# A change to a kernel

A Trainium2 kernel in Tile. Each change is traced through the code before it is run; then its result is given, and at the end why.

## The inputs

From the reference program:

~~~python
kernel_name = 'mk_perceiver_d1_seqx_r4_b6d09a'
~~~

The reference program's inputs, by name, type and shape:

~~~text
x: float32 [1, 128, 512]
ctx_2048: float32 [1, 12544, 512]
L0_xattn_Wq: float32 [512, 2048]
L0_xattn_Wk: float32 [512, 2048]
L0_xattn_Wv: float32 [512, 2048]
L0_xattn_Wo: float32 [2048, 512]
L0_attn_log_decay: float32 [16]
L0_attn_Wq: float32 [512, 512]
L0_attn_Wk: float32 [512, 512]
L0_attn_Wv: float32 [512, 512]
L0_attn_Wo: float32 [512, 512]
L0_attn_Wg1: float32 [512, 32]
L0_attn_Wg2: float32 [32, 512]
L0_attn_norm_w: float32 [512]
L0_ffn_w1: float32 [2048, 512]
L0_ffn_b1: float32 [2048]
L0_ffn_ln_g: float32 [2048]
L0_ffn_ln_b: float32 [2048]
L0_ffn_w2: float32 [512, 2048]
L0_ffn_b2: float32 [512]
~~~

## The kernel

This version passes the check below.

~~~python
from contextlib import ExitStack
import concourse.bass as bass
import concourse.tile as tile
from concourse import bass_isa, mybir
from concourse.masks import make_identity
from concourse._compat import with_exitstack
F32 = mybir.dt.float32
F32R = mybir.dt.float32r
BF16 = mybir.dt.bfloat16
I32 = mybir.dt.int32
AF = mybir.ActivationFunctionType
ALU = mybir.AluOpType
AX = mybir.AxisListType
P = 128
D = 512
NC = D // P
H = 16
HD = 128
LHD = D // H
G = 4
NG = H // G
S = 12544
NP = S // (2 * P)
FF = 2048
NF = FF // P
EPS = 1e-5
MAGIC = 12582912.0
@with_exitstack
def tile_perceiver_layer(
    ctx: ExitStack,
    tc: tile.TileContext,
    x: bass.AP,
    c: bass.AP,
    cT: bass.AP,
    x_wq: bass.AP,
    x_wkT: bass.AP,
    x_wv: bass.AP,
    x_wo: bass.AP,
    log_decay: bass.AP,
    a_wq: bass.AP,
    a_wk: bass.AP,
    a_wv: bass.AP,
    a_wo: bass.AP,
    a_wg1: bass.AP,
    a_wg2: bass.AP,
    a_norm_w: bass.AP,
    w1T: bass.AP,
    b1: bass.AP,
    ln_g: bass.AP,
    ln_b: bass.AP,
    w2T: bass.AP,
    b2: bass.AP,
    out: bass.AP,
):
    nc = tc.nc
    PSUM = bass.MemoryType.PSUM
    const = ctx.enter_context(tc.tile_pool(name="const", bufs=1))
    small = ctx.enter_context(tc.tile_pool(name="small", bufs=8))
    dram = ctx.enter_context(tc.tile_pool(name="dram", bufs=1, space=bass.MemoryType.DRAM))
    x0 = const.tile([P, D], F32, name="x0")
    nc.sync.dma_start(out=x0, in_=x)
    ident = const.tile([P, P], F32, name="ident")
    make_identity(nc, ident)
    def col(name):
        return small.tile([P, 1], F32, tag="col_" + name, name=name)
    def row_rsqrt(src, mult=1.0):
        t = small.tile(list(src.shape), F32, tag="rsq", name="rsq")
        nc.vector.tensor_scalar(t, src, mult, EPS, ALU.mult, ALU.add)
        nc.scalar.activation(t, t, AF.Sqrt)
        r = small.tile(list(src.shape), F32, tag="rsr", name="rsr")
        nc.vector.reciprocal(r, t)
        return r
    def layernorm(dst, src, width):
        n = width // 512
        st = small.tile([P, n, 6], F32, tag="bn", name="bn")
        for i in range(n):
            nc.vector.bn_stats(out=st[:, i, :], in_=src[:, i * 512 : (i + 1) * 512])
        mv = small.tile([P, 2], F32, tag="mv", name="mv")
        nc.vector.bn_aggr(out=mv, in_=st)
        r = row_rsqrt(mv[:, 1:2])
        nc.vector.tensor_scalar(dst, src, mv[:, 0:1], r, ALU.subtract, ALU.mult)
    sc_d = [[dram.tile([P, 2, 1024], F32, name=f"sc{i}_{f}") for f in range(2)] for i in range(NP)]
    mb = [const.tile([P, 1024], F32, name=f"mb{f}") for f in range(2)]
    p1 = ExitStack()
    kqp = p1.enter_context(tc.tile_pool(name="kq", bufs=1))
    kqh = kqp.tile([P, NC, 4, 512], F32R, name="kqh")
    kql = kqp.tile([P, NC, 4, 512], F32R, name="kql")
    ctp = p1.enter_context(tc.tile_pool(name="ct", bufs=2))
    with tc.tile_pool(name="pro", bufs=2) as pro, tc.tile_pool(name="pro1", bufs=1) as pro1, tc.tile_pool(
        name="ps_pro", bufs=2, space=PSUM
    ) as ps_pro:
        wq_g, wk_g = [], []
        for g in range(NG):
            t = pro.tile([P, NC, 512], F32, tag="wq", name="wq")
            nc.sync.dma_start(out=t, in_=x_wq[:, g * 512 : (g + 1) * 512].rearrange("(c p) e -> p c e", p=P))
            wq_g.append(t)
            t = pro.tile([P, G, D], F32, tag="wk", name="wk")
            nc.sync.dma_start(out=t, in_=x_wkT[g * 512 : (g + 1) * 512, :].rearrange("(h p) d -> p h d", p=P))
            wk_g.append(t)
        xn = pro1.tile([P, D], F32, name="xn")
        layernorm(xn, x0, D)
        xnT = pro1.tile([P, NC, P], F32, name="xnT")
        pt = ps_pro.tile([P, NC, P], F32, tag="t", name="pt")
        for i in range(NC):
            nc.tensor.transpose(pt[:, i, :], xn[:, i * P : (i + 1) * P], ident)
        nc.vector.tensor_copy(xnT, pt)
        def project_q(g):
            pq = ps_pro.tile([P, G, P], F32, tag="q", name="pq")
            for j in range(G):
                for cc in range(NC):
                    nc.tensor.matmul(
                        pq[:, j, :],
                        lhsT=wq_g[g][:, cc, j * HD : (j + 1) * HD],
                        rhs=xnT[:, cc, :],
                        start=(cc == 0),
                        stop=(cc == NC - 1),
                    )
            qT = pro.tile([P, G, P], F32, tag="qT", name="qT")
            nc.scalar.mul(qT, pq, HD**-0.5)
            return qT
        def project_k(g, qT):
            for cc in range(NC):
                pk = ps_pro.tile([P, G, P], F32, tag="k", name="pk")
                for j in range(G):
                    nc.tensor.matmul(
                        pk[:, j, :],
                        lhsT=wk_g[g][:, j, cc * P : (cc + 1) * P],
                        rhs=qT[:, j, :],
                        start=True,
                        stop=True,
                    )
                hi = kqh[:, cc, g, :]
                nc.scalar.copy(hi, pk.rearrange("p a b -> p (a b)"))
                nc.vector.tensor_tensor(kql[:, cc, g, :], pk.rearrange("p a b -> p (a b)"), hi, ALU.subtract)
        qT = project_q(0)
        for g in range(NG):
            nxt = project_q(g + 1) if g + 1 < NG else None
            project_k(g, qT)
            qT = nxt
    sop = p1.enter_context(tc.tile_pool(name="so", bufs=3))
    mxp = p1.enter_context(tc.tile_pool(name="mx", bufs=1))
    mx = [mxp.tile([P, 1024], F32, name=f"mx{f}") for f in range(2)]
    def load_ct(i):
        raw = ctp.tile([P, 2, NC, P], F32, tag="ctr", name="ctr")
        nc.sync.dma_start(out=raw, in_=cT[i])
        hi = ctp.tile([P, 2, NC, P], F32R, tag="cth", name="cth")
        lo = ctp.tile([P, 2, NC, P], F32R, tag="ctl", name="ctl")
        nc.scalar.copy(hi, raw)
        nc.vector.tensor_tensor(lo, raw, hi, ALU.subtract)
        return hi, lo
    with tc.tile_pool(name="ps_s", bufs=4, space=PSUM) as ps_s:
        def scores(i, f, hi, lo):
            so = sop.tile([P, 2, 1024], F32, tag="so", name="so")
            for j in range(2):
                ps = ps_s.tile([P, 2, 512], F32, tag="s", name="ps")
                for b in range(2):
                    g = 2 * f + b
                    n = 0
                    for cc in range(NC):
                        for lt, rt in ((lo, kqh), (hi, kql), (hi, kqh)):
                            nc.tensor.matmul(
                                ps[:, b, :], lhsT=lt[:, j, cc, :], rhs=rt[:, cc, g, :], start=(n == 0), stop=(n == 11)
                            )
                            n += 1
                nc.scalar.copy(so[:, j, :], ps.rearrange("p a b -> p (a b)"))
            if i == 0:
                nc.vector.tensor_tensor(mx[f], so[:, 0, :], so[:, 1, :], ALU.max)
            else:
                for j in range(2):
                    nc.vector.tensor_tensor(mx[f], mx[f], so[:, j, :], ALU.max)
            nc.sync.dma_start(out=sc_d[i][f], in_=so)
        cur = load_ct(0)
        for i in range(NP):
            nxt = load_ct(i + 1) if i + 1 < NP else None
            for f in range(2):
                scores(i, f, *cur)
                if i == NP - 1:
                    nc.gpsimd.partition_all_reduce(mb[f], mx[f], P, bass_isa.ReduceOp.max)
            cur = nxt
    p1.close()
    keep = ExitStack()
    keepp = keep.enter_context(tc.tile_pool(name="keep", bufs=1, side="right"))
    uT = [keepp.tile([P, NC, 1024], F32, name=f"uT{f}") for f in range(2)]
    lsum = [keepp.tile([P, 1024], F32, name=f"lsum{f}") for f in range(2)]
    rl = [keepp.tile([P, 1024], F32, name=f"rl{f}") for f in range(2)]
    with tc.tile_pool(name="sin", bufs=3) as sinp, tc.tile_pool(name="pr", bufs=2) as prp, tc.tile_pool(
        name="cn", bufs=2
    ) as cnp, tc.tile_pool(name="ps_u", bufs=1, space=PSUM) as ps_u:
        def load_pair(i, f):
            si = sinp.tile([P, 2, 1024], F32, tag="si", name="si")
            nc.sync.dma_start(out=si, in_=sc_d[i][f])
            raw = cnp.tile([P, 2, D], F32, tag="cr", name="cr")
            nc.sync.dma_start(out=raw, in_=c[i])
            hi = cnp.tile([P, 2, D], F32R, tag="ch", name="ch")
            lo = cnp.tile([P, 2, D], F32R, tag="cl", name="cl")
            nc.scalar.copy(hi, raw)
            nc.vector.tensor_tensor(lo, raw, hi, ALU.subtract)
            return si, hi, lo
        def soften(si, j, f):
            s = si[:, j, :]
            nc.vector.tensor_tensor(s, s, mb[f], ALU.subtract)
            pr = prp.tile([P, 1024], F32, tag="p", name="pr")
            nc.scalar.activation(pr, s, AF.Exp)
            ph = prp.tile([P, 1024], F32R, tag="ph", name="ph")
            nc.scalar.copy(ph, pr)
            return pr, ph
        def split(pr, ph, f, first):
            pl = prp.tile([P, 1024], F32R, tag="pl", name="pl")
            nc.vector.tensor_tensor(pl, pr, ph, ALU.subtract)
            if first:
                nc.vector.tensor_copy(lsum[f], pr)
            else:
                nc.vector.tensor_tensor(lsum[f], lsum[f], pr, ALU.add)
            return pl
        def weigh(pu, j, ch, cl, ph, pl, first, last):
            for b in range(2):
                for cc in range(NC):
                    n = 0
                    cs = slice(cc * P, (cc + 1) * P)
                    bs = slice(b * 512, (b + 1) * 512)
                    for lt, rt in ((cl, ph), (ch, pl), (ch, ph)):
                        nc.tensor.matmul(
                            pu[b][cc],
                            lhsT=lt[:, j, cs],
                            rhs=rt[:, bs],
                            start=(first and n == 0),
                            stop=(last and n == 2),
                        )
                        n += 1
        steps = [(f, i, j) for f in range(2) for i in range(NP) for j in range(2)]
        pairs, soft, pus = {}, {}, {}
        def start(k):
            f, i, j = steps[k]
            if j == 0:
                for n in (0, 1):
                    if k + 2 * n < len(steps):
                        f2, i2, _ = steps[k + 2 * n]
                        if (f2, i2) not in pairs:
                            pairs[f2, i2] = load_pair(i2, f2)
            soft[k] = soften(pairs[f, i][0], j, f)
        start(0)
        for k, (f, i, j) in enumerate(steps):
            if k + 1 < len(steps):
                start(k + 1)
            first, last = i == 0 and j == 0, i == NP - 1 and j == 1
            pr, ph = soft.pop(k)
            pl = split(pr, ph, f, first)
            if first:
                pus[f] = [[ps_u.tile([P, 512], F32, name=f"pu{b}_{cc}") for cc in range(NC)] for b in range(2)]
            weigh(pus[f], j, pairs[f, i][1], pairs[f, i][2], ph, pl, first, last)
            if last:
                for b in range(2):
                    for cc in range(NC):
                        dst = uT[f][:, cc, b * 512 : (b + 1) * 512]
                        if cc % 2 == 0:
                            nc.vector.tensor_copy(dst, pus[f][b][cc])
                        else:
                            nc.scalar.copy(dst, pus[f][b][cc])
                nc.gpsimd.partition_all_reduce(rl[f], lsum[f], P, bass_isa.ReduceOp.add)
                nc.vector.reciprocal(rl[f], rl[f])
    wpool = ctx.enter_context(tc.tile_pool(name="w", bufs=4))
    x1 = const.tile([P, D], F32, name="x1")
    ps_s = ctx.enter_context(tc.tile_pool(name="ps_o", bufs=1, space=PSUM))
    ps_t = ctx.enter_context(tc.tile_pool(name="ps_t", bufs=2, space=PSUM))
    ps_v = ctx.enter_context(tc.tile_pool(name="ps_v", bufs=2, space=PSUM))
    ps_m = ctx.enter_context(tc.tile_pool(name="ps_m", bufs=2, space=PSUM))
    def by_cols(w, g):
        t = wpool.tile([P, NC, 512], F32, tag="w", name="w")
        nc.sync.dma_start(out=t, in_=w[:, g * 512 : (g + 1) * 512].rearrange("(c p) e -> p c e", p=P))
        return t
    def by_rows(w, g):
        t = wpool.tile([P, 4, D], F32, tag="w", name="w")
        nc.sync.dma_start(out=t, in_=w[g * 512 : (g + 1) * 512, :].rearrange("(h p) d -> p h d", p=P))
        return t
    def transpose_into(dst, src, n):
        for i0 in range(0, n, 4):
            k = min(4, n - i0)
            pt = ps_t.tile([P, 4, P], F32, tag="t", name="pt")
            for i in range(k):
                nc.tensor.transpose(pt[:, i, :], src[:, (i0 + i) * P : (i0 + i + 1) * P], ident)
            if (i0 // 4) % 2 == 0:
                nc.vector.tensor_copy(dst[:, i0 : i0 + k, :], pt[:, :k, :])
            else:
                nc.scalar.copy(dst[:, i0 : i0 + k, :], pt[:, :k, :])
    po = ps_s.tile([P, 2, 512], F32, tag="s", name="po")
    with tc.tile_pool(name="heads", bufs=2) as heads:
        cTs = {}
        def values(g):
            f, b = g // 2, g % 2
            wv = by_cols(x_wv, g)
            pc = ps_m.tile([P, G, P], F32, tag="m", name="pc")
            for j in range(G):
                for cc in range(NC):
                    nc.tensor.matmul(
                        pc[:, j, :],
                        lhsT=wv[:, cc, j * HD : (j + 1) * HD],
                        rhs=uT[f][:, cc, b * 512 + j * P : b * 512 + (j + 1) * P],
                        start=(cc == 0),
                        stop=(cc == NC - 1),
                    )
            cTs[g] = heads.tile([P, G, P], F32, tag="cT", name="cTg")
            nc.vector.tensor_tensor(
                cTs[g].rearrange("p a b -> p (a b)"), pc.rearrange("p a b -> p (a b)"),
                rl[f][:, b * 512 : (b + 1) * 512], ALU.mult,
            )
        def outs(g):
            wo = by_rows(x_wo, g)
            for j in range(G):
                h = g * G + j
                nc.tensor.matmul(po[:, 0, :], lhsT=cTs[g][:, j, :], rhs=wo[:, j, :], start=(h == 0), stop=(h == H - 1))
        for g in range(NG + 1):
            if g < NG:
                values(g)
            if g > 0:
                outs(g - 1)
    nc.vector.tensor_tensor(x1, po[:, 0, :], x0, ALU.add)
    keep.close()
    post = ctx.enter_context(tc.tile_pool(name="post", bufs=1))
    a_w = [by_rows(w, 0) for w in (a_wq, a_wk, a_wv, a_wo)]
    wg1 = post.tile([P, NC, P], F32, name="wg1")
    nc.gpsimd.memset(wg1, 0.0)
    nc.sync.dma_start(out=wg1[:, :, :LHD], in_=a_wg1.rearrange("(c p) k -> p c k", p=P))
    wg2 = post.tile([P, D], F32, name="wg2")
    nc.gpsimd.memset(wg2, 0.0)
    nc.sync.dma_start(out=wg2[:LHD, :], in_=a_wg2)
    ld = post.tile([P, H], F32, name="ld")
    nc.sync.dma_start(out=ld, in_=log_decay.partition_broadcast(P))
    w1 = [post.tile([P, FF], F32, name=f"w1_{i}") for i in range(NC)]
    for i in range(NC):
        nc.sync.dma_start(out=w1[i], in_=w1T[i * P : (i + 1) * P, :])
    w2 = [post.tile([P, 4, D], F32, name=f"w2_{i}") for i in range(4)]
    for i in range(4):
        nc.sync.dma_start(out=w2[i], in_=w2T[i * 512 : (i + 1) * 512, :].rearrange("(f p) d -> p f d", p=P))
    rows = {}
    rpool = ctx.enter_context(tc.tile_pool(name="rows", bufs=1))
    for name, ap, n in (("nw", a_norm_w, D), ("b2", b2, D), ("b1", b1, FF), ("lg", ln_g, FF), ("lb", ln_b, FF)):
        rows[name] = rpool.tile([P, n], F32, name="row_" + name)
        nc.sync.dma_start(out=rows[name], in_=ap.partition_broadcast(P))
    di = post.tile([P, P], I32, name="di")
    nc.gpsimd.iota(di, pattern=[[1, P]], base=0, channel_multiplier=-1)
    df = post.tile([P, P], F32, name="df")
    nc.vector.tensor_copy(df, di)
    nc.vector.tensor_scalar_max(df, df, 0.0)
    decay = post.tile([P, H, P], F32, tag="decay_h", name="decay")
    for h in range(H):
        nc.scalar.activation(decay[:, h, :], df, AF.Exp, scale=ld[:, h : h + 1])
    nc.gpsimd.affine_select(
        out=decay, in_=decay, pattern=[[0, H], [1, P]], compare_op=ALU.is_ge, fill=0.0, base=0, channel_multiplier=-1
    )
    work = ctx.enter_context(tc.tile_pool(name="work", bufs=1, side="right"))
    ones = post.tile([P, P], F32, name="ones")
    nc.gpsimd.memset(ones, 1.0)
    def weight_quant(tiles, engine, name):
        parts = post.tile([P, 2, 2], F32, name=name + "_parts")
        for i, t in enumerate(tiles):
            nc.vector.tensor_reduce(
                parts[:, i // 2, i % 2 : i % 2 + 1], t, AX.XY if len(t.shape) == 3 else AX.X, ALU.add,
                apply_absolute_value=True,
            )
        part = post.tile([P, 2], F32, name=name + "_part")
        nc.vector.tensor_reduce(part, parts, AX.X, ALU.add)
        pt = ps_v.tile([P, 2], F32, tag="v", name="pt")
        nc.tensor.matmul(pt, lhsT=ones, rhs=part, start=True, stop=True)
        m = post.tile([P, 1], F32, name=name + "_m")
        nc.vector.tensor_reduce(m, pt, AX.X, ALU.add)
        nc.vector.tensor_scalar(m, m, 1.0 / (FF * D), EPS, ALU.mult, ALU.max)
        s = post.tile([P, 1], F32, name=name + "_s")
        nc.vector.reciprocal(s, m)
        for t in tiles:
            engine.tensor_scalar(t, t, s, MAGIC, ALU.mult, ALU.add)
            engine.tensor_scalar(t, t, MAGIC + 1.0, MAGIC - 1.0, ALU.min, ALU.max)
            engine.tensor_scalar(t, t, -MAGIC, 1.0, ALU.add, ALU.mult)
        return m
    m1 = weight_quant(w1, nc.vector, "wq1")
    m2 = weight_quant(w2, nc.gpsimd, "wq2")
    wq, wk, wv, wo = a_w
    xa = work.tile([P, D], F32, tag="xa", name="xa")
    layernorm(xa, x1, D)
    xaT = work.tile([P, NC, P], F32, tag="xaT", name="xaT")
    transpose_into(xaT, xa, NC)
    def project_T(w):
        pp = ps_m.tile([P, NC, P], F32, tag="m", name="pp")
        for e in range(NC):
            for cc in range(NC):
                nc.tensor.matmul(
                    pp[:, e, :],
                    lhsT=w[:, cc, e * P : (e + 1) * P],
                    rhs=xaT[:, cc, :],
                    start=(cc == 0),
                    stop=(cc == NC - 1),
                )
        return pp
    def project(lhsT, w, n):
        pp = ps_v.tile([P, D], F32, tag="v", name="pp")
        for i in range(n):
            nc.tensor.matmul(pp, lhsT=lhsT[:, i, :], rhs=w[:, i, :], start=(i == 0), stop=(i == n - 1))
        return pp
    qd = post.tile([P, NC, 4, P], F32, name="qd")
    nc.gpsimd.memset(qd, 0.0)
    pq = project_T(wq)
    for r in range(4):
        rr = slice(r * LHD, (r + 1) * LHD)
        nc.scalar.activation(qd[rr, :, r, :], pq[rr, :, :], AF.Silu)
    kT = work.tile([P, NC, P], F32, tag="kT", name="kT")
    nc.scalar.activation(kT, project_T(wk), AF.Silu)
    v = work.tile([P, D], F32, tag="v", name="v")
    nc.scalar.activation(v, project(xaT, wv, NC), AF.Silu)
    pg = ps_m.tile([P, P], F32, tag="m", name="pg")
    for cc in range(NC):
        nc.tensor.matmul(pg, lhsT=wg1[:, cc, :], rhs=xaT[:, cc, :], start=(cc == 0), stop=(cc == NC - 1))
    g1T = work.tile([P, P], F32, tag="g1T", name="g1T")
    nc.vector.tensor_copy(g1T, pg)
    pgate = ps_v.tile([P, D], F32, tag="v", name="pgate")
    nc.tensor.matmul(pgate, lhsT=g1T, rhs=wg2, start=True, stop=True)
    gate = work.tile([P, D], F32, tag="gate", name="gate")
    nc.scalar.activation(gate, pgate, AF.Sigmoid)
    po2 = ps_s.tile([P, 2, 512], F32, tag="s", name="po2")
    for e in range(NC):
        psc = ps_m.tile([P, 4, P], F32, tag="m", name="psc")
        nc.tensor.matmul(psc, lhsT=kT[:, e, :], rhs=qd[:, e, :, :], start=True, stop=True)
        sc = work.tile([P, 4, P], F32, tag="sc", name="sc", bufs=2)
        nc.vector.tensor_tensor(sc, psc, decay[:, 4 * e : 4 * e + 4, :], ALU.mult)
        for r in range(4):
            cs = slice((4 * e + r) * LHD, (4 * e + r + 1) * LHD)
            nc.tensor.matmul(po2[:, 0, cs], lhsT=sc[:, r, :], rhs=v[:, cs], start=True, stop=True)
    og = work.tile([P, D], F32, tag="og", name="og")
    nc.vector.tensor_tensor(og, po2[:, 0, :], gate, ALU.mult)
    sq = work.tile([P, D], F32, tag="sq", name="sq")
    nc.vector.tensor_tensor(sq, og, og, ALU.mult)
    ss = small.tile([P, H], F32, tag="ss", name="ss")
    nc.vector.tensor_reduce(ss, sq.rearrange("p (h e) -> p h e", h=H), AX.X, ALU.add)
    rg = row_rsqrt(ss, 1.0 / LHD)
    ogh = og.rearrange("p (h e) -> p h e", h=H)
    nc.vector.tensor_tensor(ogh, ogh, rg.unsqueeze(2).broadcast_to([P, H, LHD]), ALU.mult)
    nc.vector.tensor_tensor(og, og, rows["nw"], ALU.mult)
    ogT = work.tile([P, NC, P], F32, tag="ogT", name="ogT")
    transpose_into(ogT, og, NC)
    x2 = post.tile([P, D], F32, name="x2")
    nc.vector.tensor_tensor(x2, project(ogT, wo, NC), x1, ALU.add)
    def rms_quant(y, width, m, name):
        sq = work.tile([P, width], F32, tag="hT", name="qsq")
        sm = col("sm")
        nc.scalar.activation(sq, y, AF.Square, accum_out=sm)
        r = row_rsqrt(sm, 1.0 / width)
        nc.vector.tensor_scalar_mul(y, y, r)
        am = col("am")
        nc.vector.tensor_reduce(am, y, AX.X, ALU.max, apply_absolute_value=True)
        nc.vector.tensor_scalar_max(am, am, EPS)
        s = col("s")
        nc.vector.reciprocal(s, am)
        nc.vector.tensor_scalar_mul(s, s, 127.0)
        nc.vector.tensor_scalar(y, y, s, MAGIC, ALU.mult, ALU.add)
        nc.vector.tensor_scalar(y, y, MAGIC + 127.0, MAGIC - 128.0, ALU.min, ALU.max)
        nc.vector.tensor_scalar_add(y, y, -MAGIC)
        dq = col("dq")
        nc.vector.tensor_scalar(dq, am, m, 1.0 / 127.0, ALU.mult, ALU.mult)
        return dq
    xf = work.tile([P, D], F32, tag="xa", name="xf")
    layernorm(xf, x2, D)
    dq1 = rms_quant(xf, D, m1, "q1")
    xfT = work.tile([P, NC, P], F32, tag="xaT", name="xfT")
    transpose_into(xfT, xf, NC)
    hb = post.tile([P, FF], F32, tag="decay_h", name="hb")
    for f in range(4):
        fs = slice(f * 512, (f + 1) * 512)
        ph = ps_m.tile([P, 512], F32, tag="m", name="ph")
        for cc in range(NC):
            nc.tensor.matmul(ph, lhsT=xfT[:, cc, :], rhs=w1[cc][:, fs], start=(cc == 0), stop=(cc == NC - 1))
        nc.vector.scalar_tensor_tensor(hb[:, fs], ph, dq1, rows["b1"][:, fs], ALU.mult, ALU.add)
        nc.scalar.activation(hb[:, fs], hb[:, fs], AF.Silu)
        nc.scalar.activation(hb[:, fs], hb[:, fs], AF.Gelu)
    layernorm(hb, hb, FF)
    nc.vector.tensor_tensor(hb, hb, rows["lg"], ALU.mult)
    nc.vector.tensor_tensor(hb, hb, rows["lb"], ALU.add)
    dq2 = rms_quant(hb, FF, m2, "q2")
    hT = work.tile([P, NF, P], F32, tag="hT", name="hT")
    transpose_into(hT, hb, NF)
    py = ps_v.tile([P, D], F32, tag="v", name="py")
    for f in range(NF):
        nc.tensor.matmul(py, lhsT=hT[:, f, :], rhs=w2[f // 4][:, f % 4, :], start=(f == 0), stop=(f == NF - 1))
    y = work.tile([P, D], F32, tag="y", name="y")
    nc.vector.scalar_tensor_tensor(y, py, dq2, rows["b2"], ALU.mult, ALU.add)
    nc.vector.tensor_tensor(y, y, x2, ALU.add)
    nc.sync.dma_start(out=out, in_=y)
def kernel(
    x, ctx_2048, L0_xattn_Wq, L0_xattn_Wk, L0_xattn_Wv, L0_xattn_Wo, L0_attn_log_decay, L0_attn_Wq, L0_attn_Wk,
    L0_attn_Wv, L0_attn_Wo, L0_attn_Wg1, L0_attn_Wg2, L0_attn_norm_w, L0_ffn_w1, L0_ffn_b1, L0_ffn_ln_g,
    L0_ffn_ln_b, L0_ffn_w2, L0_ffn_b2,
):
    import numpy as np
    import concourse.bacc as bacc
    from concourse.bass_utils import run_bass_kernel_spmd
    context = np.asarray(ctx_2048)[0].reshape(NP, P, 2, NC, P)
    given = {
        "x": np.asarray(x)[0],
        "c": context.reshape(NP, P, 2, D),
        "cT": context.transpose(0, 4, 2, 3, 1),
        "x_wq": L0_xattn_Wq,
        "x_wkT": np.asarray(L0_xattn_Wk).T,
        "x_wv": L0_xattn_Wv,
        "x_wo": L0_xattn_Wo,
        "log_decay": L0_attn_log_decay,
        "a_wq": L0_attn_Wq,
        "a_wk": L0_attn_Wk,
        "a_wv": L0_attn_Wv,
        "a_wo": L0_attn_Wo,
        "a_wg1": L0_attn_Wg1,
        "a_wg2": L0_attn_Wg2,
        "a_norm_w": L0_attn_norm_w,
        "w1T": np.asarray(L0_ffn_w1).T,
        "b1": L0_ffn_b1,
        "ln_g": L0_ffn_ln_g,
        "ln_b": L0_ffn_ln_b,
        "w2T": np.asarray(L0_ffn_w2).T,
        "b2": L0_ffn_b2,
    }
    nc = bacc.Bacc("TRN2", target_bir_lowering=False, num_devices=1)
    arrays, args = {}, []
    for name, a in given.items():
        a = np.ascontiguousarray(a)
        arrays[f"in_{name}_dram"] = a
        args.append(nc.dram_tensor(f"in_{name}_dram", a.shape, mybir.dt.from_np(a.dtype), kind="ExternalInput").ap())
    args.append(nc.dram_tensor("out_0_dram", (P, D), F32, kind="ExternalOutput").ap())
    with tile.TileContext(nc) as tc:
        tile_perceiver_layer(tc, *args)
    r = run_bass_kernel_spmd(nc, [arrays], core_ids=[0])
    return r.results[0]["out_0_dram"].reshape(1, P, D)
~~~

## The check

Each version is built for the chip and then run in the instruction-level simulator with its race detector on. The run must end, and the outputs must be finite and agree with the reference within bounds. A version can fail by a data race, a semaphore race, a deadlock, NaN or inf, wrong values, a read of memory that it has not written, or a refusal by the build. The simulator fills memory that was never written with NaN and refuses most reads of bytes that still belong to an earlier tile. Tile gives a tile its slot at its first write; tiles of one tag take their slots in the order in which the code first writes them, while other ready work may be reordered; a deadlock over slots is found when the kernel is built.

## Change 1, to the kernel above

~~~diff
--- before.py
+++ after.py
@@ -59,6 +59,7 @@
     dram = ctx.enter_context(tc.tile_pool(name="dram", bufs=1, space=bass.MemoryType.DRAM))
     x0 = const.tile([P, D], F32, name="x0")
     nc.sync.dma_start(out=x0, in_=x)
+    x1 = const.tile([P, D], F32, name="x1")
     ident = const.tile([P, P], F32, name="ident")
     make_identity(nc, ident)
     def col(name):
@@ -80,186 +81,255 @@
         r = row_rsqrt(mv[:, 1:2])
         nc.vector.tensor_scalar(dst, src, mv[:, 0:1], r, ALU.subtract, ALU.mult)
     sc_d = [[dram.tile([P, 2, 1024], F32, name=f"sc{i}_{f}") for f in range(2)] for i in range(NP)]
-    mb = [const.tile([P, 1024], F32, name=f"mb{f}") for f in range(2)]
-    p1 = ExitStack()
-    kqp = p1.enter_context(tc.tile_pool(name="kq", bufs=1))
-    kqh = kqp.tile([P, NC, 4, 512], F32R, name="kqh")
-    kql = kqp.tile([P, NC, 4, 512], F32R, name="kql")
-    ctp = p1.enter_context(tc.tile_pool(name="ct", bufs=2))
-    with tc.tile_pool(name="pro", bufs=2) as pro, tc.tile_pool(name="pro1", bufs=1) as pro1, tc.tile_pool(
+    S1, S2, S3, S4, A11, A12, A22, A21 = range(8)
+    B11, B21, B22, T1, T2, T3, T4 = range(7)
+    ctp = ctx.enter_context(tc.tile_pool(name="ct", bufs=2))
+    kqx = ExitStack()
+    kqp = kqx.enter_context(tc.tile_pool(name="kq", bufs=1, side="right"))
+    kqh = [[kqp.tile([P, 2, 512], F32R, name=f"kqh{f}_{s}") for s in range(7)] for f in range(2)]
+    kql = [[kqp.tile([P, 2, 512], F32R, name=f"kql{f}_{s}") for s in range(7)] for f in range(2)]
+    def load_ct(i):
+        raw = ctp.tile([P, 8, 2, P], F32, tag="raw", name="ctr", bufs=1)
+        nc.sync.dma_start(out=raw[:, A11:, :, :], in_=cT[i])
+        return raw
+    def split_ct(raw):
+        r = lambda s: raw[:, s, :, :]
+        nc.vector.tensor_tensor(r(S1), r(A21), r(A22), ALU.add)
+        nc.vector.tensor_tensor(r(S3), r(A11), r(A21), ALU.subtract)
+        nc.vector.tensor_tensor(r(S2), r(S1), r(A11), ALU.subtract)
+        nc.vector.tensor_tensor(r(S4), r(A12), r(S2), ALU.subtract)
+        hi = ctp.tile([P, 7, 2, P], F32R, tag="hi", name="cth")
+        lo = ctp.tile([P, 7, 2, P], F32R, tag="lo", name="ctl")
+        nc.scalar.copy(hi, raw[:, :7, :, :])
+        nc.vector.tensor_tensor(lo, raw[:, :7, :, :], hi, ALU.subtract)
+        return hi, lo
+    with tc.tile_pool(name="pro", bufs=3) as pro, tc.tile_pool(name="pro1", bufs=1) as pro1, tc.tile_pool(
         name="ps_pro", bufs=2, space=PSUM
     ) as ps_pro:
-        wq_g, wk_g = [], []
-        for g in range(NG):
-            t = pro.tile([P, NC, 512], F32, tag="wq", name="wq")
-            nc.sync.dma_start(out=t, in_=x_wq[:, g * 512 : (g + 1) * 512].rearrange("(c p) e -> p c e", p=P))
-            wq_g.append(t)
-            t = pro.tile([P, G, D], F32, tag="wk", name="wk")
-            nc.sync.dma_start(out=t, in_=x_wkT[g * 512 : (g + 1) * 512, :].rearrange("(h p) d -> p h d", p=P))
-            wk_g.append(t)
-        xn = pro1.tile([P, D], F32, name="xn")
+        def load_w(h2):
+            hs = slice(h2 * 256, (h2 + 1) * 256)
+            wq = pro.tile([P, NC, 256], F32, tag="wq", name="wq")
+            nc.sync.dma_start(out=wq, in_=x_wq[:, hs].rearrange("(c p) e -> p c e", p=P))
+            wk = pro.tile([P, 2, D], F32, tag="wk", name="wk")
+            nc.sync.dma_start(out=wk, in_=x_wkT[hs, :].rearrange("(h p) d -> p h d", p=P))
+            return wq, wk
+        ws = [load_w(h2) for h2 in range(3)]
+        raw0 = load_ct(0)
+        xn = pro.tile([P, D], F32, tag="qT", name="xn", bufs=2)
         layernorm(xn, x0, D)
         xnT = pro1.tile([P, NC, P], F32, name="xnT")
-        pt = ps_pro.tile([P, NC, P], F32, tag="t", name="pt")
+        pt = ps_pro.tile([P, NC, P], F32, tag="q", name="pt")
         for i in range(NC):
             nc.tensor.transpose(pt[:, i, :], xn[:, i * P : (i + 1) * P], ident)
         nc.vector.tensor_copy(xnT, pt)
-        def project_q(g):
-            pq = ps_pro.tile([P, G, P], F32, tag="q", name="pq")
-            for j in range(G):
+        def project_q(wq):
+            pq = ps_pro.tile([P, 2, P], F32, tag="q", name="pq")
+            for j in range(2):
                 for cc in range(NC):
                     nc.tensor.matmul(
                         pq[:, j, :],
-                        lhsT=wq_g[g][:, cc, j * HD : (j + 1) * HD],
+                        lhsT=wq[:, cc, j * HD : (j + 1) * HD],
                         rhs=xnT[:, cc, :],
                         start=(cc == 0),
                         stop=(cc == NC - 1),
                     )
-            qT = pro.tile([P, G, P], F32, tag="qT", name="qT")
+            qT = pro.tile([P, 2, P], F32, tag="qT", name="qT", bufs=2)
             nc.scalar.mul(qT, pq, HD**-0.5)
             return qT
-        def project_k(g, qT):
+        def project_k(h2, wk, qT, rawb):
+            pk = ps_pro.tile([P, 2, 2, 256], F32, tag="k", name="pk")
             for cc in range(NC):
-                pk = ps_pro.tile([P, G, P], F32, tag="k", name="pk")
-                for j in range(G):
+                for j in range(2):
                     nc.tensor.matmul(
-                        pk[:, j, :],
-                        lhsT=wk_g[g][:, j, cc * P : (cc + 1) * P],
+                        pk[:, cc // 2, cc % 2, j * P : (j + 1) * P],
+                        lhsT=wk[:, j, cc * P : (cc + 1) * P],
                         rhs=qT[:, j, :],
                         start=True,
                         stop=True,
                     )
-                hi = kqh[:, cc, g, :]
-                nc.scalar.copy(hi, pk.rearrange("p a b -> p (a b)"))
-                nc.vector.tensor_tensor(kql[:, cc, g, :], pk.rearrange("p a b -> p (a b)"), hi, ALU.subtract)
-        qT = project_q(0)
-        for g in range(NG):
-            nxt = project_q(g + 1) if g + 1 < NG else None
-            project_k(g, qT)
+            g, o = h2 // 2 % 2, h2 % 2 * 256
+            nc.scalar.copy(rawb[:, :, g, :, o : o + 256], pk)
+        def operands(f, rawb):
+            b11, b12, b21, b22 = (rawb[:, a, b, :, :] for a in range(2) for b in range(2))
+            def put(s, v):
+                hi, lo = kqh[f][s], kql[f][s]
+                nc.scalar.copy(hi, v)
+                nc.vector.tensor_tensor(lo, v, hi, ALU.subtract)
+            put(B11, b11)
+            t1 = ctp.tile([P, 2, 512], F32, tag="hi", name="t1")
+            nc.vector.tensor_tensor(t1, b12, b11, ALU.subtract)
+            t2 = ctp.tile([P, 2, 512], F32, tag="lo", name="t2")
+            nc.vector.tensor_tensor(t2, b22, t1, ALU.subtract)
+            put(T2, t2)
+            nc.vector.tensor_tensor(t2, b21, t2, ALU.subtract)
+            put(T1, t1)
+            nc.vector.tensor_tensor(t1, b22, b12, ALU.subtract)
+            put(T3, t1)
+            put(B21, b21)
+            put(T4, t2)
+            put(B22, b22)
+        qT = project_q(ws[0][0])
+        for h2 in range(8):
+            if h2 + 3 < 8:
+                ws.append(load_w(h2 + 3))
+            nxt = project_q(ws[h2 + 1][0]) if h2 + 1 < 8 else None
+            if h2 % 4 == 0:
+                rawb = pro1.tile([P, 2, 2, 2, 512], F32, tag="rawb", name="rawb")
+            project_k(h2, ws[h2][1], qT, rawb)
             qT = nxt
-    sop = p1.enter_context(tc.tile_pool(name="so", bufs=3))
+            if h2 % 4 == 3:
+                operands(h2 // 4, rawb)
+            if h2 == 3:
+                cur = split_ct(raw0)
+    mbp = ctx.enter_context(tc.tile_pool(name="mb", bufs=1))
+    mb = [mbp.tile([P, 1024], F32, name=f"mb{f}") for f in range(2)]
+    iop = ctx.enter_context(tc.tile_pool(name="io", bufs=3))
+    p1 = ExitStack()
     mxp = p1.enter_context(tc.tile_pool(name="mx", bufs=1))
     mx = [mxp.tile([P, 1024], F32, name=f"mx{f}") for f in range(2)]
-    def load_ct(i):
-        raw = ctp.tile([P, 2, NC, P], F32, tag="ctr", name="ctr")
-        nc.sync.dma_start(out=raw, in_=cT[i])
-        hi = ctp.tile([P, 2, NC, P], F32R, tag="cth", name="cth")
-        lo = ctp.tile([P, 2, NC, P], F32R, tag="ctl", name="ctl")
-        nc.scalar.copy(hi, raw)
-        nc.vector.tensor_tensor(lo, raw, hi, ALU.subtract)
-        return hi, lo
-    with tc.tile_pool(name="ps_s", bufs=4, space=PSUM) as ps_s:
-        def scores(i, f, hi, lo):
-            so = sop.tile([P, 2, 1024], F32, tag="so", name="so")
-            for j in range(2):
-                ps = ps_s.tile([P, 2, 512], F32, tag="s", name="ps")
-                for b in range(2):
-                    g = 2 * f + b
-                    n = 0
-                    for cc in range(NC):
-                        for lt, rt in ((lo, kqh), (hi, kql), (hi, kqh)):
-                            nc.tensor.matmul(
-                                ps[:, b, :], lhsT=lt[:, j, cc, :], rhs=rt[:, cc, g, :], start=(n == 0), stop=(n == 11)
-                            )
-                            n += 1
-                nc.scalar.copy(so[:, j, :], ps.rearrange("p a b -> p (a b)"))
+    tmp = p1.enter_context(tc.tile_pool(name="tmp", bufs=1))
+    psx = ExitStack()
+    ps_s = psx.enter_context(tc.tile_pool(name="ps_s", bufs=8, space=PSUM))
+    def scores(i, f, hi, lo):
+        def product(ps, a, b, first):
+            n = 0
+            for cc in range(2):
+                for lt, rt in ((lo, kqh), (hi, kql), (hi, kqh)):
+                    nc.tensor.matmul(
+                        ps, lhsT=lt[:, a, cc, :], rhs=rt[f][b][:, cc, :], start=(first and n == 0), stop=(n == 5),
+                        skip_group_check=True,
+                    )
+                    n += 1
+            return ps
+        def bank():
+            return ps_s.tile([P, 512], F32, tag="s", name="ps")
+        so = iop.tile([P, 2, 1024], F32, tag="io", name="so")
+        c11, c12, c21, c22 = (so[:, j, b * 512 : (b + 1) * 512] for j in range(2) for b in range(2))
+        p1s = tmp.tile([P, 512], F32, tag="p1", name="p1s")
+        u2 = tmp.tile([P, 512], F32, tag="u2", name="u2")
+        u3 = tmp.tile([P, 512], F32, tag="u3", name="u3")
+        p1 = product(bank(), A11, B11, True)
+        nc.scalar.copy(p1s, p1)
+        p6 = product(bank(), S2, T2, True)
+        nc.vector.tensor_tensor(u2, p6, p1s, ALU.add)
+        p7 = product(bank(), S3, T3, True)
+        nc.vector.tensor_tensor(u3, p7, u2, ALU.add)
+        p5 = product(bank(), S1, T1, True)
+        nc.vector.tensor_tensor(c22, p5, u3, ALU.add)
+        p4 = product(bank(), A22, T4, True)
+        nc.vector.tensor_tensor(c21, p4, u3, ALU.add)
+        product(p1, A12, B21, False)
+        nc.scalar.copy(c11, p1)
+        product(p5, S4, B22, False)
+        def finish():
+            nc.vector.tensor_tensor(c12, p5, u2, ALU.add)
             if i == 0:
                 nc.vector.tensor_tensor(mx[f], so[:, 0, :], so[:, 1, :], ALU.max)
             else:
                 for j in range(2):
                     nc.vector.tensor_tensor(mx[f], mx[f], so[:, j, :], ALU.max)
             nc.sync.dma_start(out=sc_d[i][f], in_=so)
-        cur = load_ct(0)
-        for i in range(NP):
-            nxt = load_ct(i + 1) if i + 1 < NP else None
-            for f in range(2):
-                scores(i, f, *cur)
-                if i == NP - 1:
-                    nc.gpsimd.partition_all_reduce(mb[f], mx[f], P, bass_isa.ReduceOp.max)
-            cur = nxt
+        return finish
+    units = [(i, f) for i in range(NP - 2) for f in range(2)]
+    units += [(i, f) for f in range(2) for i in (NP - 2, NP - 1)]
+    cts = {0: cur}
+    last = None
+    for i, f in units:
+        if i + 1 not in cts and i + 1 < NP:
+            raw = load_ct(i + 1)
+        last = scores(i, f, *cts[i])
+        if (i, f) != units[-1]:
+            last()
+        if i + 1 not in cts and i + 1 < NP and (f == 1 or i == NP - 2):
+            cts[i + 1] = split_ct(raw)
+        if (i, f) == (NP - 1, 0):
+            nc.gpsimd.partition_all_reduce(mb[0], mx[0], P, bass_isa.ReduceOp.max)
+    kqx.close()
+    prx = ExitStack()
+    prp = prx.enter_context(tc.tile_pool(name="pr", bufs=2, side="right", reuse_waits="tile"))
+    def load_pair(i, f):
+        si = iop.tile([P, 2, 1024], F32, tag="io", name="si")
+        nc.sync.dma_start(out=si, in_=sc_d[i][f])
+        raw = ctp.tile([P, 2, D], F32, tag="raw", name="cr", bufs=1)
+        nc.sync.dma_start(out=raw, in_=c[i])
+        hi = ctp.tile([P, 2, D], F32R, tag="hi", name="ch")
+        lo = ctp.tile([P, 2, D], F32R, tag="lo", name="cl")
+        return si, hi, lo, raw
+    def split_pair(si, hi, lo, raw):
+        nc.scalar.copy(hi, raw)
+        nc.vector.tensor_tensor(lo, raw, hi, ALU.subtract)
+    def soften(si, j, f):
+        s = si[:, j, :]
+        nc.vector.tensor_tensor(s, s, mb[f], ALU.subtract)
+        nc.scalar.activation(s, s, AF.Exp)
+        ph = prp.tile([P, 1024], F32R, tag="ph", name="ph")
+        nc.scalar.copy(ph, s)
+        return s, ph
+    def split(pr, ph):
+        pl = prp.tile([P, 1024], F32R, tag="pl", name="pl")
+        nc.vector.tensor_tensor(pl, pr, ph, ALU.subtract)
+        return pl
+    def weigh(pu, j, ch, cl, ph, pl, first, last):
+        for b in range(2):
+            for cc in range(NC):
+                cs = slice(cc * P, (cc + 1) * P)
+                bs = slice(b * 512, (b + 1) * 512)
+                for n, (lt, rt) in enumerate(((cl, ph), (ch, pl), (ch, ph))):
+                    nc.tensor.matmul(
+                        pu[b][cc], lhsT=lt[:, j, cs], rhs=rt[:, bs], start=(first and n == 0), stop=(last and n == 2)
+                    )
+    steps = [(f, i, j) for f in range(2) for i in range(NP) for j in range(2)]
+    pairs, soft = {}, {}
+    def prefetch(k):
+        if k < len(steps):
+            f, i, j = steps[k]
+            if j == 0:
+                pairs[f, i] = load_pair(i, f)
+    def start(k):
+        if k < len(steps):
+            f, i, j = steps[k]
+            if j == 0:
+                split_pair(*pairs[f, i])
+            soft[k] = soften(pairs[f, i][0], j, f)
+    prefetch(0)
+    start(0)
+    last()
+    psx.close()
+    nc.gpsimd.partition_all_reduce(mb[1], mx[1], P, bass_isa.ReduceOp.max)
     p1.close()
     keep = ExitStack()
-    keepp = keep.enter_context(tc.tile_pool(name="keep", bufs=1, side="right"))
+    keepp = keep.enter_context(tc.tile_pool(name="keep", bufs=1))
     uT = [keepp.tile([P, NC, 1024], F32, name=f"uT{f}") for f in range(2)]
     lsum = [keepp.tile([P, 1024], F32, name=f"lsum{f}") for f in range(2)]
     rl = [keepp.tile([P, 1024], F32, name=f"rl{f}") for f in range(2)]
-    with tc.tile_pool(name="sin", bufs=3) as sinp, tc.tile_pool(name="pr", bufs=2) as prp, tc.tile_pool(
-        name="cn", bufs=2
-    ) as cnp, tc.tile_pool(name="ps_u", bufs=1, space=PSUM) as ps_u:
-        def load_pair(i, f):
-            si = sinp.tile([P, 2, 1024], F32, tag="si", name="si")
-            nc.sync.dma_start(out=si, in_=sc_d[i][f])
-            raw = cnp.tile([P, 2, D], F32, tag="cr", name="cr")
-            nc.sync.dma_start(out=raw, in_=c[i])
-            hi = cnp.tile([P, 2, D], F32R, tag="ch", name="ch")
-            lo = cnp.tile([P, 2, D], F32R, tag="cl", name="cl")
-            nc.scalar.copy(hi, raw)
-            nc.vector.tensor_tensor(lo, raw, hi, ALU.subtract)
-            return si, hi, lo
-        def soften(si, j, f):
-            s = si[:, j, :]
-            nc.vector.tensor_tensor(s, s, mb[f], ALU.subtract)
-            pr = prp.tile([P, 1024], F32, tag="p", name="pr")
-            nc.scalar.activation(pr, s, AF.Exp)
-            ph = prp.tile([P, 1024], F32R, tag="ph", name="ph")
-            nc.scalar.copy(ph, pr)
-            return pr, ph
-        def split(pr, ph, f, first):
-            pl = prp.tile([P, 1024], F32R, tag="pl", name="pl")
-            nc.vector.tensor_tensor(pl, pr, ph, ALU.subtract)
+    with tc.tile_pool(name="ps_u", bufs=1, space=PSUM, reuse_waits="tile") as ps_u:
+        prefetch(2)
+        for k, (f, i, j) in enumerate(steps):
+            first, last = i == 0 and j == 0, i == NP - 1 and j == 1
+            pr, ph = soft.pop(k)
+            pl = split(pr, ph)
+            start(k + 1)
+            prefetch(k + 3)
             if first:
+                pu = [[ps_u.tile([P, 512], F32, name=f"pu{b}_{cc}") for cc in range(NC)] for b in range(2)]
                 nc.vector.tensor_copy(lsum[f], pr)
             else:
                 nc.vector.tensor_tensor(lsum[f], lsum[f], pr, ALU.add)
-            return pl
-        def weigh(pu, j, ch, cl, ph, pl, first, last):
-            for b in range(2):
-                for cc in range(NC):
-                    n = 0
-                    cs = slice(cc * P, (cc + 1) * P)
-                    bs = slice(b * 512, (b + 1) * 512)
-                    for lt, rt in ((cl, ph), (ch, pl), (ch, ph)):
-                        nc.tensor.matmul(
-                            pu[b][cc],
-                            lhsT=lt[:, j, cs],
-                            rhs=rt[:, bs],
-                            start=(first and n == 0),
-                            stop=(last and n == 2),
-                        )
-                        n += 1
-        steps = [(f, i, j) for f in range(2) for i in range(NP) for j in range(2)]
-        pairs, soft, pus = {}, {}, {}
-        def start(k):
-            f, i, j = steps[k]
-            if j == 0:
-                for n in (0, 1):
-                    if k + 2 * n < len(steps):
-                        f2, i2, _ = steps[k + 2 * n]
-                        if (f2, i2) not in pairs:
-                            pairs[f2, i2] = load_pair(i2, f2)
-            soft[k] = soften(pairs[f, i][0], j, f)
-        start(0)
-        for k, (f, i, j) in enumerate(steps):
-            if k + 1 < len(steps):
-                start(k + 1)
-            first, last = i == 0 and j == 0, i == NP - 1 and j == 1
-            pr, ph = soft.pop(k)
-            pl = split(pr, ph, f, first)
-            if first:
-                pus[f] = [[ps_u.tile([P, 512], F32, name=f"pu{b}_{cc}") for cc in range(NC)] for b in range(2)]
-            weigh(pus[f], j, pairs[f, i][1], pairs[f, i][2], ph, pl, first, last)
+            weigh(pu, j, pairs[f, i][1], pairs[f, i][2], ph, pl, first, last)
             if last:
                 for b in range(2):
                     for cc in range(NC):
                         dst = uT[f][:, cc, b * 512 : (b + 1) * 512]
                         if cc % 2 == 0:
-                            nc.vector.tensor_copy(dst, pus[f][b][cc])
+                            nc.vector.tensor_copy(dst, pu[b][cc])
                         else:
-                            nc.scalar.copy(dst, pus[f][b][cc])
+                            nc.scalar.copy(dst, pu[b][cc])
                 nc.gpsimd.partition_all_reduce(rl[f], lsum[f], P, bass_isa.ReduceOp.add)
-                nc.vector.reciprocal(rl[f], rl[f])
-    wpool = ctx.enter_context(tc.tile_pool(name="w", bufs=4))
-    x1 = const.tile([P, D], F32, name="x1")
+            if i == 2 and j == 0 and f == 1:
+                nc.vector.reciprocal(rl[0], rl[0])
+    nc.vector.reciprocal(rl[1], rl[1])
+    prx.close()
+    wpool = ctx.enter_context(tc.tile_pool(name="w", bufs=4, side="right"))
     ps_s = ctx.enter_context(tc.tile_pool(name="ps_o", bufs=1, space=PSUM))
     ps_t = ctx.enter_context(tc.tile_pool(name="ps_t", bufs=2, space=PSUM))
     ps_v = ctx.enter_context(tc.tile_pool(name="ps_v", bufs=2, space=PSUM))
@@ -494,7 +564,7 @@
     given = {
         "x": np.asarray(x)[0],
         "c": context.reshape(NP, P, 2, D),
-        "cT": context.transpose(0, 4, 2, 3, 1),
+        "cT": context.transpose(0, 4, 2, 3, 1).reshape(NP, P, 4, 2, P)[:, :, [0, 1, 3, 2]],
         "x_wq": L0_xattn_Wq,
         "x_wkT": np.asarray(L0_xattn_Wk).T,
         "x_wv": L0_xattn_Wv,
~~~

### Trace

1. The diff in order.
 - `x1` moves up in `const`, at 2 KiB.
 - `mb` moves out of `const` into pool `mb`, entered on `ctx`.
 - Pool `ct` is now entered on `ctx`, with tags `raw` (bufs=1), `hi` and `lo` (bufs=2). `kqh`/`kql` become 28 tiles `[P, 2, 512]` on the right side.
 - `split_ct` builds four operand sums. The prologue works on pairs of heads, with `rawb`, `operands` and temporaries on tags `hi`/`lo`.
 - Pool `io` (bufs=3) on `ctx` serves both `so` and `si`. `mx` and `tmp` sit on `p1`, and `ps_s` has 8 banks.
 - `scores` uses seven products plus accumulation into `p1` and `p5`. The last `finish` is deferred.
 - The second pass reuses `ct` and `io`, puts `pr` on the right and `keep` on the left, and `prefetch`/`start` are reordered.
 - `wpool` moves to the right side. The host array `cT` is permuted. The code after it is not changed.

2. Is the algebra right? S1=A21+A22, S2=S1-A11, S3=A11-A21, S4=A12-S2; T1=B12-B11, T2=B22-T1, T3=B22-B12, and `t2 = b21 - t2` gives T4=B21-T2. Then u2=P1+S2·T2, u3=u2+S3·T3, c22=u3+S1·T1, c21=u3+A22·T4, c11=A11·B11+A12·B21, c12=u2+S1·T1+S4·B22. For c21, u3 - A22(T2-B21) is the Winograd form. All four agree.

3. Does the host order fit? `reshape(NP, P, 4, 2, P)` joins (j, half), giving A11, A12, A21, A22; `[0, 1, 3, 2]` gives A11, A12, A22, A21, matching indices 4 to 7. `hi` reads `raw[:, :7]`, which is S1..S4, A11, A12, A22, all written by then. Closed.

4. Does the deferred accumulation lose its partial sum? `product(p1, A12, B21, False)` has no start flag and lands in p1's own bank. Each product tile is one 2 KiB bank, so no other start flag clears its bits. The Trainium skill's PSUM page allows a synchronised read in the middle of a group, and `nc.scalar.copy(p1s, p1)` is such a read, ordered by Tile. p5 is read into c22 before it is extended, and c12 reads it afterwards. Closed.

5. Slots in pass one. `raw` has one slot: `load_ct(1)` is first written after `split_ct(raw0)` has read raw0. Tag `hi` takes t1(f0), cth0, t1(f1), cth1; each needs only the tile two earlier released. In the last units (47,0),(48,0),(47,1),(48,1), cts[47] and cts[48] hold both slots and no third is needed until `split_pair` for pair 0, which waits for scores(47,1), already issued. No cycle.

6. Slots in pass two. At k=1, `start(2)` reads the raw of pair 1 and then `prefetch(4)` writes `raw` again. `io` then holds pairs 0, 1, 2. At k=3 `prefetch(6)` takes the slot of pair 0, whose last reads, by `split` and `lsum` at k=1, came earlier. The `hi` tile of pair 2 is written at k=3 in `start(4)`, after `weigh` at k=1. Closed. For the deferred `last()`, `so` and its bank are held by an already traced tile, and `psx.close()` follows it.

7. PSUM: the prologue uses q 2 banks and k 2 x 2 banks, 6 in all. `ps_s` uses 8, `ps_u` 8, and the tail 2+2+2+2. It fits.

8. SBUF in pass one, in KiB per partition. `const` is x0 2, x1 2, ident 0.5, in all 4.5. `small` has rsq 0.5, rsr 0.5, bn 0.75, mv 0.25, four cols 1 and ss 0.5, in all 3.5. `ct` is 8 + 14 + 14 = 36. `mb` is 8, `io` 24, `mx` 8, `tmp` 6. `kq` is 28 x 4 = 112. The sum is 202 against about 208 usable, per the Trainium skill's SBUF page. The prologue is 8 + 36 + 112 + `pro` (12+12+4) + `pro1` (2+16) = 202. Both fit.

9. SBUF in pass two: 8 + 36 + 8 + 24 + `keep` 48 + `pr` 16 = 140. It fits.

10. SBUF in the tail: which pools are still open there? `kqx`, `p1`, `prx` and `keep` are closed. The lines `ctp = ctx.enter_context(tc.tile_pool(name="ct", bufs=2))` and `iop = ctx.enter_context(tc.tile_pool(name="io", bufs=3))` tie `ct` and `io` to the function's own stack, and no printed line closes them. In the old code the corresponding pools sat in `p1` or in `with` blocks and were gone before the tail.

11. Left side of the tail: const 4.5 + small 3.5 + ct 36 + mb 8 + io 24 = 76. `post`: wg1 2, wg2 2, w1 4 x 8 = 32, w2 4 x 8 = 32, di/df/ones 1.5, decay_h 8, qd 8, x2 2, plus small tiles, about 87.5. `rows`: 2+2+8+8+8 = 28. The left total is about 191.5.

12. Right side of the tail: `w` at bufs=4 with `[P, 4, 512]` F32 is 32. `work`: xa 2, xaT 2, kT 2, v 2, g1T 0.5, gate 2, sc 4, og 2, sq 2, ogT 2, hT 8, y 2, about 30.5. The whole sum is about 254, some 46 above 208 and above even the 224 active. Without `work` it is already 223.5.

13. Does the same count accept the passing code? There it is const 12.5 + small 3.5 + w 32 + post 87.5 + rows 28 + work 30.5 = 194, which fits. The change adds exactly ct 36 + io 24 = 60. Could `keep` have covered it? No: `keep.close()` comes before `post`, so its 48 is already excluded from both sums.

14. Forecast: the arithmetic, slots and banks of the two passes hold. The tail asks for about 254 KiB per partition because `ct` and `io` outlive their use. This is fixed when the pools are laid out, on every schedule and before any run, so the build is expected to refuse the kernel for lack of SBUF space.

Verdict before the run: the build refuses it (chance of passing: 6 in 100).

### Result

The version was refused by the build.

~~~text
ValueError: Not enough space for pool "rows" with 28 kb per partition, max_allocated=0 in MemoryType.SB. There was 12.03125 kb per partition left
  Pool allocated at kernel.py:405
  line 595, in kernel: tile_perceiver_layer(tc, *args)
~~~

## Trying a fix

Steps 10 to 14 found this fault. The message names pool `rows`: it asks for 28 KiB with 12.03125 left, since `ct` 36 and `io` 24 stay open under `post`. `mb`, 8, stays open between them, so all three pools have to close before `post`.

~~~diff
--- before.py
+++ after.py
@@ -84,5 +84,6 @@
     S1, S2, S3, S4, A11, A12, A22, A21 = range(8)
     B11, B21, B22, T1, T2, T3, T4 = range(7)
-    ctp = ctx.enter_context(tc.tile_pool(name="ct", bufs=2))
+    hold = ExitStack()
+    ctp = hold.enter_context(tc.tile_pool(name="ct", bufs=2))
     kqx = ExitStack()
     kqp = kqx.enter_context(tc.tile_pool(name="kq", bufs=1, side="right"))
@@ -182,7 +183,7 @@
             if h2 == 3:
                 cur = split_ct(raw0)
-    mbp = ctx.enter_context(tc.tile_pool(name="mb", bufs=1))
+    mbp = hold.enter_context(tc.tile_pool(name="mb", bufs=1))
     mb = [mbp.tile([P, 1024], F32, name=f"mb{f}") for f in range(2)]
-    iop = ctx.enter_context(tc.tile_pool(name="io", bufs=3))
+    iop = hold.enter_context(tc.tile_pool(name="io", bufs=3))
     p1 = ExitStack()
     mxp = p1.enter_context(tc.tile_pool(name="mx", bufs=1))
@@ -386,4 +387,5 @@
     nc.vector.tensor_tensor(x1, po[:, 0, :], x0, ALU.add)
     keep.close()
+    hold.close()
     post = ctx.enter_context(tc.tile_pool(name="post", bufs=1))
     a_w = [by_rows(w, 0) for w in (a_wq, a_wk, a_wv, a_wo)]
~~~

Closing `hold` after `keep` frees `io`, `mb` and `ct` in reverse order, 68 KiB in all. The tail then needs about 186 of 208, `work` included. Until `keep.close()` the largest later sum is about 160: 8 + 68 + `keep` 48 + `heads` 4 + `w` 32. Reuse by `post` only adds waits on finished readers. The remaining risk is a fault in the two passes that the build refusal hid, such as the products' bounds or a slot order. Chance of passing: 87 in 100.

The patched version passed the check.

The run confirms that closing `ct`, `mb` and `io` before `post` makes the layout fit and that the patched version passes; it was not run on a chip. It does not confirm the forecast's totals of 160 and 186 singly. The patch cures the fault for the check. It adds no order inside the two passes and gives up no part of the change. The three hunks were tested only together.

## Why change 1 failed

The rule that decides the case is that the pools open at one time have to fit in the usable bytes of a partition, whether or not any tile in them is still read. The sizes come from the printed tiles, and the limit from the message and the Trainium skill's SBUF page.

Before the change the score and context pools closed with `p1` or with their `with` blocks ahead of the tail. Only `mb` stayed, inside `const`.

On a chip. The build refuses this version, so no program exists and nothing reaches a chip.

The trace in hindsight. Steps 10 to 12 decided it, and their finding stands: `ct` and `io` stay open, `keep` is gone, and the tail passes 208. The sum of 223.5 without `work` fits the refusal falling at `rows`. Step 13's 194 and the added 60 also stand.

Step 5 is false in "each needs only the tile two earlier released". For cth1 that tile is cth0, but the slot of t1(f1) is already free and is enough. Its finding of no cycle is unharmed.

The message settles only the tail space. The patched version changes pool lifetimes alone, so its pass supports the algebra, slots and banks of steps 2 to 7 in the simulator. No second fault showed.

To carry over. When a change moves pools from a phase's own stack or `with` block to the function's stack, add up every pool still open where the later phases open theirs, not only in the phases that were rewritten.
